# A change to a kernel

A Trainium2 kernel in raw Bass. Each change is traced through the code before it is run; then its result is given, and at the end why.

## The inputs

The reference program's inputs, by name, type and shape:

~~~text
x: float32 [8, 256, 512]
ctx_2048: float32 [8, 256, 512]
mask_BxS2_bk0: bool [8, 256]
L0_attn_q_weight: float32 [512, 512]
L0_attn_k_weight: float32 [512, 512]
L0_attn_v_weight: float32 [512, 512]
L0_attn_o_weight: float32 [512, 512]
L0_attn_q_bias: float32 [512]
L0_attn_k_bias: float32 [512]
L0_attn_v_bias: float32 [512]
L0_attn_o_bias: float32 [512]
L0_ffn_Wg: float32 [1408, 512]
L0_ffn_Wu: float32 [1408, 512]
L0_ffn_Wd: float32 [512, 1408]
L0_ffn_Wr: float32 [8, 512]
L0_ffn_Ag: float32 [8, 16, 512]
L0_ffn_Bg: float32 [8, 1408, 16]
L0_ffn_Au: float32 [8, 16, 512]
L0_ffn_Bu: float32 [8, 1408, 16]
L0_ffn_Ad: float32 [8, 16, 1408]
L0_ffn_Bd: float32 [8, 512, 16]
L1_attn_Wq: float32 [512, 512]
L1_attn_bq: float32 [512]
L1_attn_Wk: float32 [512, 512]
L1_attn_bk: float32 [512]
L1_attn_Wv: float32 [512, 512]
L1_attn_bv: float32 [512]
L1_attn_Wo: float32 [512, 512]
L1_attn_bo: float32 [512]
L1_xattn_ssm_kernel: float32 [32, 512]
L1_xattn_D: float32 [32]
L1_ffn_w1: float32 [2048, 512]
L1_ffn_b1: float32 [2048]
L1_ffn_ln_g: float32 [2048]
L1_ffn_ln_b: float32 [2048]
L1_ffn_w2: float32 [512, 2048]
L1_ffn_b2: float32 [512]
~~~

## The kernel

This version passes the check below. Parts that the changes do not touch are left out, as marked.

~~~python
from contextlib import ExitStack
import numpy as np
import concourse.bass as bass
from concourse import mybir
F32 = mybir.dt.float32
F32R = mybir.dt.float32r
BF16 = mybir.dt.bfloat16
ALU = mybir.AluOpType
ACT = mybir.ActivationFunctionType
AX = mybir.AxisListType
P = 128
B, T, D = 8, 256, 512
N = B * T
KT = D // P
CHUNK = 64
NC = N // CHUNK
# ... lines 17 to 23 left out
DFF, FT = 1408, 11
E_, R_ = 8, 16
INNER, IT = 2048, 16
SH, SD = 32, 8
TB = T // P
class Chain:
    def __init__(self, engine, sem, i=None, per=0):
        self.engine, self.sem, self.i, self.per, self.n = engine, sem, i, per, 0
# ... lines 32 to 37 left out
class Maker:
    def __init__(self, nc, ctx):
        self.nc, self.ctx = nc, ctx
    def sb(self, name, shape, dt=F32, side="left"):
        return self.ctx.enter_context(self.nc.sbuf_tensor(name, shape, dt, side=side))
    def ps(self, name, shape, dt=F32):
        return self.ctx.enter_context(self.nc.psum_tensor(name, shape, dt))
# ... lines 45 to 55 left out
        mk = Maker(nc, ctx)
# ... lines 57 to 59 left out
        wide = mk.sb("a0_wt", [P, 3, KT, D])
# ... lines 61 to 64 left out
        offset = mk.sb("a0_offset", [P, 2])
# ... lines 66 to 86 left out
        s_ = {n: sem(f"a0_{n}") for n in names}
        got_w = [sem(f"a0_got_w{w}") for w in range(4)]
        got_x = [sem(f"a0_got_x{k}") for k in range(KT)]
# ... lines 90 to 309 left out
def attention0_core(nc, io, sem, keep):
    HALF = HEADS0 // 2
    SLOTS = HALF // 2
    NS = 2 * B
    RING = 3
# ... lines 315 to 343 left out
        mk = Maker(nc, ctx)
# ... lines 345 to 399 left out
                def add(s, w):
                    b, f0 = s // 2, s % 2 * F2
                    pool.wait_ge(ring_read, ring_at["qkv"[w], s] + 1)
                    yv = y[:, w, :, :].rearrange("p f (c t) -> p f c t", t=CHUNK)
                    cb = keep["cb"][:, w, f0:f0 + F2, b * CB_:(b + 1) * CB_]
                    pool.tensor_tensor(yv, yv, cb.unsqueeze(3).broadcast_to([P, F2, CB_, CHUNK]), ALU.add
                                       ).then_inc(y_added, 1)
# ... lines 407 to 612 left out
def attention0_finish(nc, io, sem, keep):
    NT = N // P
    RING, RR = 4, 8
    SPAN = KT * NC
    held = ExitStack()
    xt = Maker(nc, held).sb("x_rows1", [P, NT, D], side="right")
    keep["rows1"].update(held=held, rows=xt)
    with ExitStack() as ctx:
        mk = Maker(nc, ctx)
        wide = mk.sb("a2_wide", [P, KT, D])
        beta = mk.sb("a2_beta", [P, KT])
        winv = mk.sb("a2_winv", [P, KT])
# ... lines 625 to 648 left out
        stats = mk.sb("a2_stats", [P, NT, 10])
# ... lines 650 to 655 left out
        s_ = {n: sem(f"a2_{n}") for n in names}
        got_x = [sem(f"a2_got_x{b}") for b in range(B)]
# ... lines 658 to 721 left out
                dve.tensor_scalar(pdiag[:, :], keep["ident"][0:NC, 0:NC], peak[:, :], None, ALU.mult).then_inc(s_["pdiag_ready"], 1)
# ... lines 723 to 746 left out
                ch.step(dve.tensor_tensor(tdiag[:, :], tinv[0:NC, :], keep["ident"][0:NC, 0:NC], ALU.mult))
# ... lines 748 to 850 left out
def attention0(nc, io, sem, keep):
    with ExitStack() as ctx:
        mk = Maker(nc, ctx)
        keep["rows1"] = {}
        own = dict(keep, ws=mk.sb("ws", [P, 4 * KT]), unit=mk.sb("unit", [P, NC]),
# ... lines 856 to 861 left out
        attention0_prepare(nc, io, sem, own)
        attention0_core(nc, io, sem, own)
        attention0_finish(nc, io, sem, own)
STAGES = [attention0]
def constants(nc, ctx):
    mk = Maker(nc, ctx)
    keep = dict(ident=mk.sb("ident", [P, P]), identb=mk.sb("identb", [P, P], BF16),
                neghalf=mk.sb("neghalf", [P, 1]))
    made = ctx.enter_context(nc.semaphore("identity_made"))
    with nc.Block() as block:
        @block.gpsimd
        def _(pool):
            pool.memset(keep["ident"][:, :], 0.0).then_inc(made, 1)
# ... lines 875 to 878 left out
            pool.tensor_copy(keep["identb"][:, :], keep["ident"][:, :]).then_inc(made, 1)
# ... lines 880 to 882 left out
def cross_attention(nc, io, sem, keep):
    NT = N // P
    CT, RAW, HALF = 3, 5, DFF // 2
    xt = keep["rows1"]["rows"]
    CUT = ((0, 6), (6, FT))
    ER = E_ * R_
    BLOCKED = 1e30
    held = ExitStack()
    fix = Maker(nc, held)
    keep["experts"] = own = dict(
        held=held, wg=[fix.sb(f"f_wg{h}", [P, KT, DFF], F32R) for h in range(2)],
# ... lines 894 to 902 left out
    with keep["rows1"]["held"], ExitStack() as ctx:
        mk = Maker(nc, ctx)
# ... lines 905 to 914 left out
        factor = mk.sb("c_factor", [P, NT])
        prob = mk.sb("c_prob", [P, 2, T])
# ... lines 917 to 929 stand in the diff
        piece_in = [sem(f"c_piece_in{u}") for u in range(RAW)]
        def staged(n):
            kind, a, c = PIECES[n]
            wide = {"a": KT * ER, "t": P * (CUT[c][1] - CUT[c][0])}.get(kind, HALF)
            return raw[:, n % RAW, 0:wide]
        def parts(n):
            kind, a, c = PIECES[n]
            if kind in "gu":
                return [own["w" + kind][h][:, a, c * HALF:(c + 1) * HALF] for h in range(2)]
            if kind == "a":
                return [own["wa"][h][:, a, :, :].rearrange("p k e -> p (k e)") for h in range(2)]
            return [own["ad"][h][:, CUT[c][0]:CUT[c][1], :].rearrange("p f e -> p (f e)") for h in range(2)]
        with nc.Block() as block:
            @block.sync
            def _(sp):
                def load_x(b):
                    if b >= CT:
                        sp.wait_ge(s_["added"], TB * (b - CT + 1))
                    sp.dma_start(ct[:, b % CT, :, :], io["ctx"][b * T:(b + 1) * T, :].rearrange("(n p) f -> p n f", p=P)
                                 ).then_inc(got_x[b % CT], 16)
                    sp.dma_start(cf[:, b % CT, :, :], io["ctxFM"].rearrange("(k p) t -> p k t", p=P)[:, :, b * T:(b + 1) * T]
                                 ).then_inc(got_x[b % CT], 16)
                def load_piece(n):
                    kind, a, c = PIECES[n]
                    if n >= RAW:
                        sp.wait_ge(s_["w_low"], n - RAW + 1)
                    dst = staged(n)
                    if kind in "gu":
                        src = io["WgT" if kind == "g" else "WuT"][a * P:(a + 1) * P, c * HALF:(c + 1) * HALF]
                    elif kind == "a":
                        src, dst = io["AuT" if a else "AgT"].rearrange("(k p) e -> p k e", p=P), dst.rearrange("p (k e) -> p k e", e=ER)
                    else:
                        src = io["AdT"].rearrange("(f p) e -> p f e", p=P)[:, CUT[c][0]:CUT[c][1], :]
                        dst = dst.rearrange("p (f e) -> p f e", e=ER)
                    sp.dma_start(dst, src).then_inc(piece_in[n % RAW], 16)
# ... lines 965 to 967 left out
                load_x(2)
                for n in range(RAW):
# ... lines 970 to 984 stand in the diff
                        inverse_roots(pool, stats, n, s_["var_ready"], n + 1, s_["root_ready"], keep)
            @block.tensor
            def _(pe):
                for s in range(NT + 3):
                    n = s
                    if n < NT:
                        if n >= 2:
                            pe.wait_ge(s_["xf_ready"], n - 1)
                        for k in range(KT):
                            last = pe.transpose(pxf[n % 2][:, k * P:(k + 1) * P], xt[:, n, k * P:(k + 1) * P],
# ... lines 995 to 997 left out
                    if 0 <= n < NT:
                        pe.wait_ge(s_["xf_ready"], n + 1)
                        pe.wait_ge(got_x[n // TB % CT], 32 * (n // TB // CT + 1))
# ... lines 1001 to 1007 left out
                    if 0 <= n < NT:
                        pe.wait_ge(s_["pt_ready"], n + 1)
                        if n >= 2:
                            pe.wait_ge(s_["added"], n - 1)
# ... lines 1012 to 1025 left out
            def _(act):
                for s in range(NT + 6):
                    n = s
                    if n < NT:
# ... lines 1030 to 1032 left out
                        act.activation(xf[:, n % 2, :, :], pxf[n % 2][:, :].rearrange("p (k t) -> p k t", k=KT),
                                       ACT.Copy).then_inc(s_["xf_ready"], 1)
                    n = s - 1
                    if 0 <= n < NT:
# ... lines 1037 to 1039 left out
                        act.activation(prob[:, n % 2, :], score[:, n % 2, :], ACT.Exp, bias=negmax[:, n:n + 1],
                                       accum_out=rowsum[:, n:n + 1]).then_inc(s_["exp_done"], 1)
# ... lines 1042 to 1105 left out
                            dve.tensor_tensor(parts(n)[1], staged(n), parts(n)[0], ALU.subtract).then_inc(s_["w_low"], 1)
STAGES.append(cross_attention)
def expert_feedforward(nc, io, sem, keep):
    ER = E_ * R_
    SCALING = 2.0
    NS = B * FT
    WR, BR, XT = 2, 3, 3
# ... lines 1113 to 1117 left out
    for step in range(-1, B + 1):
# ... lines 1119 to 1125 left out
    own = keep["experts"]
    wg, wu, wa, ad, bd, wr = (own[n] for n in ("wg", "wu", "wa", "ad", "bd", "wr"))
    with own["held"], ExitStack() as ctx:
        mk = Maker(nc, ctx)
# ... lines 1130 to 1132 left out
        xt = mk.sb("f_xt", [P, XT, TB, D])
# ... lines 1134 to 1139 left out
        weigh = mk.sb("f_weigh", [P, 2, 2, T])
# ... lines 1141 to 1149 left out
        stats = mk.sb("f_stats", [P, TB, 10])
        gu = [mk.ps(f"f_gu{n}", [P, 2, T]) for n in range(3)]
        pout = [mk.ps(f"f_pout{n}", [P, 512]) for n in range(TB)]
        pt = [mk.ps(f"f_pt{n}", [P, 512]) for n in range(2)]
# ... lines 1154 to 1162 left out
        s_ = {n: sem(f"f_{n}") for n in names}
        gu_done = [sem(f"f_gu_done_{n}") for n in CHOICES]
        got_entry = [sem(f"f_got_entry{u}") for u in range(2)]
        got_x = [sem(f"f_got_x{u}") for u in range(XT)]
        stored = [sem(f"f_stored{u}") for u in range(XT)]
        def rows(name, b):
            return io[name][b * T:(b + 1) * T, :].rearrange("(n p) f -> p n f", p=P)
        with nc.Block() as block:
# ... lines 1171 to 1207 left out
                def turn_x(b, q):
                    claim(f"x{q}", b)
                    pe.wait_ge(got_x[b % XT], 16 * (b // XT + 1))
                    for k in range(KT):
                        last = pe.transpose(misc[:, k * P:(k + 1) * P], xt[:, b % XT, q, k * P:(k + 1) * P], keep["ident"][:, :])
                    last.then_inc(s_["x_turned"], 1)
# ... lines 1214 to 1338 left out
                def store_x(b):
                    act.wait_ge(s_["x_ready"], (b + 1) * TB)
                    act.dma_start(rows("x3", b), xt[:, b % XT, :, :]).then_inc(stored[b % XT], 16)
# ... lines 1342 to 1439 left out
            def _(dve):
# ... lines 1441 to 1461 left out
                def route_choose(k):
                    src = 1 + k
# ... lines 1464 to 1601 left out
def attention1(nc, io, sem, keep):
    G = GROUPS1
    PR = G // 2
    RING = 4
    XT = 4
    STEPS = range(-2, B)
    PIECES = 2 * KT
    SUMMED = {(0, 0): 0, (0, 1): 1, (0, 2): 2, (1, 0): 3, (1, 1): 4, (1, 2): 5, (2, 0): 6, (2, 1): 7}
    MEANS_IN, SCALE_IN = 3, 3
# ... lines 1611 to 1618 stand in the diff
    def real(b):
        return 0 <= b < B
    def owner(step, item):
        return step + (0 if item[0] == "o" else 2 if item[0] == "x" else 1)
    ring_at = {}
    for step in STEPS:
# ... lines 1625 to 1627 left out
    with ExitStack() as ctx:
        mk = Maker(nc, ctx)
        w = [mk.sb(f"d_w{h}", [P, 4, KT, D], F32R) for h in range(2)]
        staging = mk.sb("d_staging", [P, 2, KT, D])
# ... lines 1632 to 1638 stand in the diff
        low = mk.sb("d_low", [P, 2, 2, KT, T], F32R)
        v = mk.sb("d_v", [P, 2, TB, D])
        ones = mk.sb("d_ones", [P, HD1])
# ... lines 1642 to 1650 left out
        stats = mk.sb("d_stats", [P, B, TB, 8])
        wq = mk.sb("d_wq", [P, 2, INNER], BF16)
        offset = mk.sb("d_offset", [P, 2])
        wsum = mk.sb("d_wsum", [P, PIECES])
        wall = mk.sb("d_wall", [P, PIECES])
        ring = [mk.ps(f"d_ring{n}", [P, 512]) for n in range(RING)]
        st = mk.ps("d_st", [P, 2, TB, T])
        pav = [mk.ps(f"d_pav{n}", [P, 2, T]) for n in range(2)]
        names = ("rows_in", "w_high", "w_split", "made", "ring_done", "ring_read", "xh_done", "high_done", "sT_done", "exp_done",
                 "av_done", "av_steps", "feat_done", "fh_done", "fl_done", "orow_added", "tail_steps", "var_ready",
                 "eps_added", "root_ready", "x_ready", "wsum_ready", "wall_ready", "wmean_steps", "winv_ready", "w_scaled",
                 "w_clamped", "w_ready")
        s_ = {n: sem(f"d_{n}") for n in names}
        piece_in = [sem(f"d_piece_in{n}") for n in range(2)]
# ... lines 1665 to 1670 stand in the diff
            def _(sp):
                def load_x(b):
                    sp.dma_start(xt[:, b, :, :], io["x3"][b * T:(b + 1) * T, :].rearrange("(n p) f -> p n f", p=P)
                                 ).then_inc(got_x[b % XT], 16)
                def load_piece(m):
                    if m < 2:
                        sp.wait_ge(s_["w_split"], m + 3)
                    elif m < PIECES + 2:
# ... lines 1679 to 1684 left out
                    else:
                        sp.dma_start(wraw[:, m % 2, :].rearrange("p (j o) -> p j o", o=D),
                                     io["w2"].rearrange("(k j p) o -> k p j o", p=P, k=KT)[k]).then_inc(got_w[m % 2], 16)
# ... lines 1688 to 1693 stand in the diff
                        sp.wait_ge(s_["w_split"], n - 1)
                    sp.dma_start(staging[:, n % 2, :, :], io[f"W1{name}"].rearrange("(k p) o -> p k o", p=P)
                                 ).then_inc(piece_in[n % 2], 16)
# ... lines 1697 to 1704 left out
                for b in range(B):
# ... lines 1706 to 1708 left out
                    if b > SCALE_IN:
                        for c in (2 * (b - SCALE_IN - 1), 2 * (b - SCALE_IN - 1) + 1):
                            send_piece(c)
                            if c + 2 < PIECES:
# ... lines 1713 to 1720 stand in the diff
                for step in STEPS:
                    if step == MEANS_IN:
                        pool.wait_ge(s_["wsum_ready"], PIECES)
                        pool.partition_all_reduce(wall[:, :], wsum[:, :], P, bass.bass_isa.ReduceOp.add).then_inc(s_["wall_ready"], 1)
                    b = step + 1
                    if real(b):
                        pool.wait_ge(s_["ring_read"], ring_at["x1", b] + 1)
                        for q in range(TB):
                            pool.tensor_tensor(xt[:, b, q, :], xt[:, b, q, :], orow[:, :], ALU.add
                                               ).then_inc(s_["orow_added"], 1)
                    b = step
                    if real(b):
                        for q in range(TB):
# ... lines 1734 to 1738 left out
                            pool.tensor_tensor(stats[:, b, q, 1:2], stats[:, b, q, 0:1], keep["neghalf"][:, :], ALU.pow
                                               ).then_inc(s_["root_ready"], 1)
            @block.tensor
            def _(pe):
                def claim(item, b):
                    n = ring_at[item, b]
                    if n >= RING:
                        pe.wait_ge(s_["ring_read"], n - RING + 1)
                    return ring[n % RING]
                def turn_x(b, q):
                    dst = claim(f"x{q}", b)
                    pe.wait_ge(got_x[b % XT], 16 * (b // XT + 1))
                    for k in range(KT):
                        last = pe.transpose(dst[:, k * P:(k + 1) * P], xt[:, b, q, k * P:(k + 1) * P], keep["ident"][:, :])
                    last.then_inc(s_["ring_done"], 1)
                def project(b, wi, half):
                    dst = claim("qk"[wi] + str(half), b)
# ... lines 1756 to 1767 left out
                def project_v(b, q):
                    dst, m = claim(f"v{q}", b), 0
# ... lines 1770 to 1776 left out
                def scores(b, pr):
                    if pr == 0:
                        pe.wait_ge(s_["ring_read"], ring_at["k1", b] + 1)
                    dst = [claim(f"s{pr}{e}", b) for e in range(2)]
                    for q in range(TB):
                        cols = slice(q * P, (q + 1) * P)
                        for m, (qs, ks) in enumerate(((high, high), (high, low), (low, high))):
                            for e in range(2):
                                rows = slice(e * HD1, (e + 1) * HD1)
# ... lines 1786 to 1789 left out
                def turned_scores(b, pr):
# ... lines 1791 to 1795 left out
                    for t in range(TB):
                        cols = slice(t * P, (t + 1) * P)
                        for m, (ks, qs) in enumerate(((high, high), (low, high), (high, low))):
                            for e in range(2):
                                rows = slice(e * HD1, (e + 1) * HD1)
                                pe.matmul(st[:, e, t, :], ks[rows, b % 2, 1, pr, cols], qs[rows, b % 2, 0, pr, :],
                                          start=(m == 0), stop=False)
                        for e in range(2):
                            rows = slice(e * HD1, (e + 1) * HD1)
# ... lines 1805 to 1820 left out
                def outputs(b, q):
                    dst, m = claim(f"o{q}", b), 0
# ... lines 1823 to 1830 left out
                def turn_max(b):
                    dst = claim("max", b)
# ... lines 1833 to 1837 left out
                for step in STEPS:
                    now, nxt, far = real(step), real(step + 1), real(step + 2)
# ... lines 1840 to 1944 left out
            def _(dve):
# ... lines 1946 to 2004 left out
                dve.tensor_tensor(which[:, :], keep["ident"][:, 0:PR], keep["ident"][:, HD1:HD1 + PR], ALU.add
                                  ).then_inc(s_["made"], 1)
# ... lines 2007 to 2012 left out
                for step in STEPS:
                    now, nxt, far = real(step), real(step + 1), real(step + 2)
# ... lines 2015 to 2061 left out
                    if nxt:
                        n = ring_at["max", step + 1]
                        dve.wait_ge(s_["ring_done"], n + 1)
                        dve.tensor_copy(nmaxT[:, :], ring[n % RING][:, 0:T]).then_inc(s_["ring_read"], 1)
                    if step == -2:
                        split(2)
                    if step == -1:
# ... lines 2069 to 2111 stand in the diff
            at = planes[:, u, t, DIAG:SD, :, :]
# ... lines 2113 to 2226 stand in the diff
                    return ap.rearrange("p (d b i) -> p d b i", d=DIAG, i=SD)
                def products(h):
                    u = h % 2
# ... lines 2230 to 2280 stand in the diff
    NT = N // P
    GT = 4
    NG = NT // GT
# ... lines 2284 to 2286 left out
    own = keep["ternary"]
    wmean, winv = own["wmean"], own["winv"]
# ... lines 2289 to 2300 left out
    with own["held"], ExitStack() as ctx:
        mk = Maker(nc, ctx)
# ... lines 2303 to 2312 left out
        xt = own["rows"]
        xq = mk.sb("g_xq", [P, 2, D])
        junk = mk.sb("g_junk", [P, 2, INNER], BF16)
# ... lines 2316 to 2335 left out
        stats = mk.sb("g_stats", [P, NT, 10])
# ... lines 2337 to 2345 left out
        s_ = {n: sem(f"g_{n}") for n in names}
        stored = sem("g_stored")
        def tiles(g):
            return slice(g * GT, (g + 1) * GT)
        with nc.Block() as block:
            @block.sync
            def _(sp):
                sp.dma_start(brow[:, :], io["b1"].broadcast_to([4, INNER])).then_inc(s_["b1_in"], 16)
                for k in range(KT):
                    sp.dma_start(w1[:, k, :], io["ternary"][k]).then_inc(s_["got_w1"], 16)
                sp.dma_start(gain[:, :], io["lng"].broadcast_to([P, INNER])).then_inc(s_["gain_in"], 16)
                sp.dma_start(shift[:, :], io["lnb"].broadcast_to([P, INNER])).then_inc(s_["shift_in"], 16)
                for k in range(KT):
                    sp.dma_start(w2[:, k * 4:(k + 1) * 4, :], io["ternary"][KT + k].rearrange("p (j o) -> p j o", o=D)
                                 ).then_inc(s_["got_w2"], 16)
# ... lines 2361 to 2367 stand in the diff
                ch = Chain(pool, s_["ms_steps"])
                def root(row, n, length, done):
                    ch.step(pool.tensor_scalar(row[:, n + 1:n + 2], row[:, n:n + 1], 1.0 / length, EPS, ALU.mult, ALU.add))
                    pool.tensor_tensor(row[:, n + 2:n + 3], row[:, n + 1:n + 2], keep["neghalf"][:, :], ALU.pow).then_inc(done, 1)
                for s in STEPS:
# ... lines 2373 to 2379 left out
                    if t is not None:
                        pool.wait_ge(s_["q1_ready"], t + 1)
                        if t >= 4:
                            pool.wait_ge(s_["shifted"], t - 3)
                        if t == 0:
                            pool.wait_ge(s_["b2_in"], 16)
                        pool.tensor_tensor(xt[:, t, :], xt[:, t, :], b2[:, :], ALU.add).then_inc(s_["b2_added"], 1)
# ... lines 2387 to 2399 left out
            def _(act):
# ... lines 2401 to 2406 left out
                def gelu(t):
                    act.wait_ge(s_["silu_done"], t + 1)
                    act.activation(ha[:, t % 3, :], ha[:, t % 3, :], ACT.Gelu, accum_out=hs[:, t, 0:1]).then_inc(s_["gelu_done"], 1)
                act.wait_ge(s_["consts"], 4)
                for s in STEPS:
                    g = group_at(s, 3)
                    if g is not None:
# ... lines 2414 to 2416 left out
                        if g == 0:
                            act.wait_ge(s_["b1_in"], 16)
                            act.activation(bhigh[:, :], brow[:, :], ACT.Copy).then_inc(s_["bhigh_ready"], 1)
# ... lines 2420 to 2428 left out
                    if t is not None:
                        act.wait_ge(s_["mean_ready"], t + 1)
                        act.activation(junk[:, 0, :], ha[:, t % 3, :], ACT.Square, bias=hs[:, t, 1:2],
                                       accum_out=hs[:, t, 2:3]).then_inc(s_["var1"], 1)
                    t = tile_at(s, 0)
                    if t is not None:
# ... lines 2435 to 2437 left out
                        act.activation(q1f[:, t % 2, :, :], pq1[:, :].rearrange("p (k t) -> p k t", k=KT), ACT.Identity,
                                       bias=minus[:, :]).then_inc(s_["turn_read"], 1)
# ... lines 2440 to 2518 left out
            def _(dve):
# ... lines 2520 to 2550 left out
                dve.tensor_tensor(takes[:, 0:1], keep["ident"][0:4, 1:2], keep["ident"][0:4, 3:4], ALU.add).then_inc(s_["consts"], 1)
# ... lines 2552 to 2554 left out
                for s in STEPS:
# ... lines 2556 to 2565 left out
                        dve.scalar_tensor_tensor(y, y, hs[:, t, 4:5], shift[:, :], ALU.mult, ALU.add).then_inc(s_["shifted"], 1)
# ... lines 2567 to 2569 left out
                        dve.tensor_scalar(hs[:, t, 1:2], hs[:, t, 0:1], -1.0 / INNER, None, ALU.mult).then_inc(s_["mean_ready"], 1)
# ... lines 2571 to 2593 left out
                    if t is not None:
                        dve.wait_ge(s_["shifted"], t + 1)
# ... lines 2596 to 2598 left out
                    if t is not None:
# ... lines 2600 to 2602 left out
                        dve.scalar_tensor_tensor(x, pout[:, :], row2[:, t, 6:7], x, ALU.mult, ALU.add).then_inc(s_["added"], 1)
                        dve.wait_ge(s_["added"], t + 1)
# ... lines 2605 to 2607 left out
                    if t is not None:
                        row, y = row2[:, t, :], hc[:, t % 4, :]
# ... lines 2610 to 2612 left out
                        dve.tensor_scalar(y, y, row[:, 7:8], ROUND, ALU.mult, ALU.add).then_inc(s_["q2_ready"], 1)
# ... lines 2614 to 2621 left out
def layouts(inputs):
    a = {k: np.asarray(v) for k, v in inputs.items()}
    cont = np.ascontiguousarray
    x = a["x"].reshape(N, D)
    ctx = a["ctx_2048"].reshape(N, D)
# ... lines 2627 to 2634 left out
    out["WgT"], out["WuT"], out["WdT"], out["WrT"] = (cont(f[k].T) for k in ("Wg", "Wu", "Wd", "Wr"))
    out["AgT"] = cont(f["Ag"].reshape(E_ * R_, D).T)
    out["AuT"] = cont(f["Au"].reshape(E_ * R_, D).T)
    out["Bg"] = cont(f["Bg"].transpose(0, 2, 1).reshape(E_ * R_, DFF))
    out["Bu"] = cont(f["Bu"].transpose(0, 2, 1).reshape(E_ * R_, DFF))
    out["AdT"] = cont(f["Ad"].reshape(E_ * R_, DFF).T)
    out["Bd"] = cont(f["Bd"].transpose(0, 2, 1).reshape(E_ * R_, D))
    for w in "qkvo":
        out[f"W1{w}"] = a[f"L1_attn_W{w}"]
    out["b1qk"] = cont(np.stack([a[f"L1_attn_b{w}"] for w in "qk"]).reshape(2, KT, P).transpose(2, 0, 1))
# ... lines 2645 to 2651 stand in the diff
    out["b1"] = a["L1_ffn_b1"].reshape(1, INNER)
    out["lng"] = a["L1_ffn_ln_g"].reshape(1, INNER)
    out["lnb"] = a["L1_ffn_ln_b"].reshape(1, INNER)
    out["b2"] = a["L1_ffn_b2"].reshape(1, D)
    return out
def program(nc, io, stages=STAGES):
    with ExitStack() as ctx:
        keep = constants(nc, ctx)
        for stage in stages:
            used = []
            def sem(name):
                used.append(nc.alloc_semaphore(name=name))
                return used[-1]
# ... lines 2665 to 2667 left out
def kernel(**inputs):
# ... lines 2669 to 2671 left out
    arrays, io = {}, {}
    for name, a in layouts(inputs).items():
        arrays[f"in_{name}"] = a
        io[name] = nc.dram_tensor(f"in_{name}", a.shape, mybir.dt.from_np(a.dtype), kind="ExternalInput").ap()
    for name, (shape, dt) in SCRATCH.items():
        io[name] = nc.dram_tensor(name, shape, dt, kind="Internal").ap()
    io["x6"] = nc.dram_tensor("out", [N, D], F32, kind="ExternalOutput").ap()
# ... lines 2679 to 2681 left out
~~~

## The check

Each version is built for the chip and then run in the instruction-level simulator with its race detector on. The run must end, and the outputs must be finite and agree with the reference within bounds. A version can fail by a data race, a semaphore race, a deadlock, NaN or inf, wrong values, a read of memory that it has not written, or a refusal by the build. The simulator fills memory that was never written with NaN and refuses most reads of bytes that still belong to an earlier tile.

## Change 1, to the kernel above

~~~diff
--- before.py
+++ after.py
@@ -917,13 +917,15 @@
         probT = mk.sb("c_probT", [P, 2, TB, P])
         stats = mk.sb("c_stats", [P, NT, 10])
         raw = mk.sb("c_raw", [P, RAW, 6 * P])
+        lags = mk.sb("c_lags", [SH, P + D])
+        skip = mk.sb("c_skip", [SH, 1])
         pxf = [mk.ps(f"c_pxf{i}", [P, 512]) for i in range(2)]
         psc = [mk.ps(f"c_psc{i}", [P, 512]) for i in range(2)]
         ppt = [mk.ps(f"c_ppt{i}", [P, 512]) for i in range(2)]
         pout = [mk.ps(f"c_pout{i}", [P, 512]) for i in range(2)]
         names = ("got_mask", "got_small", "mask_made", "mask_steps", "xf_done", "xf_ready", "sc_done", "score_steps", "max_ready",
                  "exp_done", "pt_done", "pt_ready", "out_done", "added", "steps", "var_ready", "root_ready", "x_ready",
-                 "w_high", "w_low")
+                 "w_high", "w_low", "got_taps", "skip_added", "taps_out")
         s_ = {n: sem(f"c_{n}") for n in names}
         got_x = [sem(f"c_got_x{u}") for u in range(CT)]
         stored = sem("c_stored")
@@ -970,15 +972,22 @@
                     load_piece(n)
                 sp.dma_start(own["bd"][:, :], io["Bd"]).then_inc(s_["got_small"], 16)
                 sp.dma_start(own["wr"][:, :, :], io["WrT"].rearrange("(k p) e -> p k e", p=P)).then_inc(s_["got_small"], 16)
+                sp.dma_start(lags[:, :], io["taps"]).then_inc(s_["got_taps"], 16)
+                sp.dma_start(skip[:, :], io["skip"].rearrange("o h -> h o")).then_inc(s_["got_taps"], 16)
                 for s in range(NT):
                     if s % 2 == 0 and CT <= s // 2 + 1 < B:
                         load_x(s // 2 + 1)
                     for n in pieces_of(s):
                         if n + RAW < NP:
                             load_piece(n + RAW)
+                sp.wait_ge(s_["skip_added"], 1)
+                sp.dma_start(io["lags"], lags[:, :]).then_inc(s_["taps_out"], 16)
                 sp.wait_ge(s_["got_small"], 32)
+                sp.wait_ge(s_["taps_out"], 16)
             @block.gpsimd
             def _(pool):
+                pool.wait_ge(s_["got_taps"], 32)
+                pool.tensor_tensor(lags[:, P:P + 1], lags[:, P:P + 1], skip[:, :], ALU.add).then_inc(s_["skip_added"], 1)
                 for s in range(NT + 5):
                     n = s - 4
                     if 0 <= n < NT:
@@ -1611,8 +1620,7 @@
     held = ExitStack()
     fix = Maker(nc, held)
     wmean, winv = fix.sb("g_wmean", [P, 2]), fix.sb("g_winv", [P, 2])
-    rows = fix.sb("x_rows", [P, B * TB, D])
-    keep["ternary"] = dict(held=held, wmean=wmean, winv=winv, rows=rows)
+    keep["ternary"] = dict(held=held, wmean=wmean, winv=winv)
     SCALE = G ** -0.5
     ITEMS = ("q0", "q1", "k0", "k1", "v0", "v1", "s00", "s01", "s10", "s11", "o0", "s20", "s21", "s30", "s31", "x0", "x1",
              "o1", "max")
@@ -1632,7 +1640,7 @@
         beta = mk.sb("d_beta", [P, 2, KT])
         vrow = mk.sb("d_vrow", [P, D])
         orow = mk.sb("d_orow", [P, D])
-        xt = rows[:, :, :].rearrange("p (b q) f -> p b q f", q=TB)
+        xt = mk.sb("d_x", [P, B, TB, D])
         xh = mk.sb("d_xh", [P, KT, T], F32R)
         xl = mk.sb("d_xl", [P, KT, T], F32R)
         high = mk.sb("d_high", [P, 2, 2, KT, T], F32R)
@@ -1665,6 +1673,7 @@
         got_x = [sem(f"d_got_x{u}") for u in range(XT)]
         got_w = [sem(f"d_got_w{u}") for u in range(2)]
         sent_w = [sem(f"d_sent_w{u}") for u in range(2)]
+        stored = sem("d_stored")
         wraw = staging[:, :, :, :].rearrange("p n k o -> p n (k o)")
         with nc.Block() as block:
             @block.sync
@@ -1688,6 +1697,9 @@
                 def send_piece(c):
                     sp.wait_ge(s_["w_ready"], c + 1)
                     sp.dma_start(io["ternary"][c], wq[:, c % 2, :]).then_inc(sent_w[c % 2], 16)
+                def store_x(b, q):
+                    sp.wait_ge(s_["x_ready"], b * TB + q + 1)
+                    sp.dma_start(io["x4"][(b * TB + q) * P:(b * TB + q + 1) * P, :], xt[:, b, q, :]).then_inc(stored, 16)
                 load_x(0)
                 for n, name in enumerate("qkvo"):
                     if n >= 2:
@@ -1713,8 +1725,14 @@
                                 load_piece(PIECES + c + 2)
                     if b + XT < B:
                         load_x(b + XT)
+                    if b >= 1:
+                        for q in range(TB):
+                            store_x(b - 1, q)
+                for q in range(TB):
+                    store_x(B - 1, q)
                 for u in range(2):
                     sp.wait_ge(sent_w[u], 16 * KT)
+                sp.wait_ge(stored, 16 * B * TB)
             @block.gpsimd
             def _(pool):
                 pool.wait_ge(s_["rows_in"], 48)
@@ -2069,43 +2087,44 @@
                         split(3)
                 normal(B - 1, 1)
 STAGES.append(attention1)
+def by_heads(ap, n):
+    return ap.rearrange("(b h i) f -> h b i f", b=B, i=2 * SD)[n]
 def long_convolution(nc, io, sem, keep):
     NT = N // P
     DIAG = SD // 2 + 1
     FAR = SD // 2 - 1
     WIDE = SD + SD // 2
     BS = B * SD
-    RING = 6
-    BACK = 6
+    RING = 5
+    CR, QR, ZR = 3, 3, 2
+    own_rows = Maker(nc, keep["ternary"]["held"]).sb("x_rows", [P, NT, D])
+    keep["ternary"]["rows"] = rows = own_rows
     with ExitStack() as ctx:
         mk = Maker(nc, ctx)
-        cx = mk.sb("e_cx", [P, KT, B, SH, WIDE])
-        qx = mk.sb("e_qx", [P, KT, B, SH, WIDE])
-        zf = mk.sb("e_zf", [P, KT, N])
-        skip = mk.sb("e_skip", [SH, 1])
-        lags = mk.sb("e_lags", [SH, P + D])
-        toep = mk.sb("e_toep", [P, 3, D])
+        cx = mk.sb("e_cx", [P, CR, KT, B, 2, WIDE])
+        qx = mk.sb("e_qx", [P, QR, KT, B, 2, WIDE])
+        zf = mk.sb("e_zf", [P, ZR, KT, B, 2, SD])
+        toep = mk.sb("e_toep", [P, CR, 2, D])
         kv = mk.sb("e_kv", [P, 2, DIAG, KT, BS])
         planes = mk.sb("e_planes", [P, 2, KT, SD, B, WIDE])
+        junk = mk.sb("e_junk", [P, 2, D])
         stats = mk.sb("e_stats", [P, NT, 6])
         py = [mk.ps(f"e_py{n}", [P, 512]) for n in range(RING)]
-        pt = [mk.ps(f"e_pt{n}", [P, 512]) for n in range(2)]
-        rows = keep["ternary"]["rows"]
-        names = ("got_taps", "skip_added", "taps_out", "x_turned", "q_ready", "c_ready", "c_copied", "kv_ready", "q_taken", "y_done",
-                 "z_ready", "z_wrapped", "z_added", "add_steps", "z_turned", "added", "mean_ready", "square_ready",
-                 "root_steps", "root_ready", "x_ready")
+        pc = mk.ps("e_pc", [P, 2, KT * BS])
+        px = mk.ps("e_px", [P, 512])
+        pz = mk.ps("e_pz", [P, 512])
+        names = ("x_turned", "q_ready", "c_ready", "kv_ready", "y_done", "z_ready", "z_wrapped", "z_added", "add_steps", "z_turned",
+                 "added", "mean_ready", "square_ready", "root_steps", "root_ready", "x_ready")
         s_ = {n: sem(f"e_{n}") for n in names}
-        got_c = [sem(f"e_got_c{k}") for k in range(KT)]
-        got_t = [sem(f"e_got_t{u}") for u in range(3)]
+        got_c = [sem(f"e_got_c{u}") for u in range(CR)]
+        got_t = [sem(f"e_got_t{u}") for u in range(CR)]
+        got_x = [sem(f"e_got_x{u}") for u in range(4)]
         def every(h, first, diagonals):
-            at = cx[:, 0, :, h, first:]
-            return bass.AP(tensor=at.tensor, offset=at.offset, ap=[at.ap[0], [1, diagonals], [SH * WIDE, KT * B], [1, SD]])
-        def shifted(t, wide, h, diagonals):
-            at = wide[:, t, :, h, :]
-            return bass.AP(tensor=at.tensor, offset=at.offset, ap=[at.ap[0], [1, diagonals], [SH * WIDE, B], [1, SD]])
-        def still(t, wide, h, diagonals):
-            at = wide[:, t, :, h, :]
-            return bass.AP(tensor=at.tensor, offset=at.offset, ap=[at.ap[0], [0, diagonals], [SH * WIDE, B], [1, SD]])
+            at = cx[:, h // 2 % CR, 0, :, h % 2, first:]
+            return bass.AP(tensor=at.tensor, offset=at.offset, ap=[at.ap[0], [1, diagonals], [2 * WIDE, KT * B], [1, SD]])
+        def query(t, h, step, diagonals):
+            at = qx[:, h // 2 % QR, t, :, h % 2, :]
+            return bass.AP(tensor=at.tensor, offset=at.offset, ap=[at.ap[0], [step, diagonals], [2 * WIDE, B], [1, SD]])
         def own(u, t):
             return planes[:, u, t, 0:DIAG, :, 0:SD]
         def moved(u, t):
@@ -2113,114 +2132,137 @@
             return bass.AP(tensor=at.tensor, offset=at.offset + 1, ap=[at.ap[0], [B * WIDE + 1, FAR], [WIDE, B], [1, SD]])
         def some(u, first, last):
             return planes[:, u, :, first:last, :, :].rearrange("p t d b i -> p t (d b) i")[:, :, :, 0:SD]
-        def wide_queries(n):
-            heads = slice(n % 2 * 16, n % 2 * 16 + 16)
-            near, far = (qx[:, :, n // 2, heads, part] for part in (slice(0, SD), slice(SD, WIDE)))
-            return near, far, py[n % RING][:, :].rearrange("p (k s i) -> p k s i", k=KT, i=SD)
         with nc.Block() as block:
             @block.sync
             def _(sp):
-                def taps(h):
-                    row = io["lags"][h:h + 1, :]
-                    window = bass.AP(tensor=row.tensor, offset=row.offset + 1, ap=[[1, P], [1, D]])
-                    sp.dma_start(toep[:, h % 3, :], window).then_inc(got_t[h % 3], 16)
-                sp.dma_start(lags[:, :], io["taps"]).then_inc(s_["got_taps"], 16)
-                sp.dma_start(skip[:, :], io["skip"].rearrange("o h -> h o")).then_inc(s_["got_taps"], 16)
-                for k in range(KT):
-                    sp.dma_start(zf[:, k, :], io["ctxRev"][k * P:(k + 1) * P, :]).then_inc(got_c[k], 16)
-                    if k == 0:
-                        sp.wait_ge(s_["skip_added"], 1)
-                        sp.dma_start(io["lags"], lags[:, :]).then_inc(s_["taps_out"], 16)
-                    else:
-                        sp.wait_ge(s_["taps_out"], 16)
-                        taps(k - 1)
-                for h in range(3, SH):
-                    sp.wait_ge(s_["y_done"], (h - 2) * KT)
-                    taps(h)
+                def contexts(n):
+                    if n >= CR:
+                        sp.wait_ge(s_["kv_ready"], 2 * (n - CR) + 2)
+                    sp.dma_start(cx[:, n % CR, :, :, :, :].rearrange("p k b h w -> p (k b h w)"), io["ctxRev"][n]
+                                 ).then_inc(got_c[n % CR], 16)
+                def taps(n):
+                    if n >= CR:
+                        sp.wait_ge(s_["y_done"], (2 * (n - CR) + 2) * KT)
+                    row = io["lags"][2 * n:2 * n + 1, :]
+                    window = bass.AP(tensor=row.tensor, offset=row.offset + 1, ap=[[1, P], [P + D, 2], [1, D]])
+                    sp.dma_start(toep[:, n % CR, :, :], window).then_inc(got_t[n % CR], 16)
+                def tokens(n):
+                    if n >= 4:
+                        sp.wait_ge(s_["x_turned"], n - 3)
+                    sp.dma_start(rows[:, n, :], by_heads(io["x4"], n)).then_inc(got_x[n % 4], 16)
+                for n in range(NT):
+                    contexts(n)
+                    taps(n)
+                    tokens(n)
             @block.gpsimd
             def _(pool):
-                pool.wait_ge(s_["got_taps"], 32)
-                pool.tensor_tensor(lags[:, P:P + 1], lags[:, P:P + 1], skip[:, :], ALU.add).then_inc(s_["skip_added"], 1)
                 ch = Chain(pool, s_["add_steps"])
-                pool.wait_ge(s_["c_copied"], 2 * KT)
-                for h in range(SH):
-                    u = h % 2
+                def sums(h):
+                    u, n = h % 2, h // 2
                     pool.wait_ge(s_["z_wrapped"], (h + 1) * FAR)
                     ch.step(pool.tensor_tensor(some(u, 0, 4), some(u, 0, 4), some(u, 4, 8), ALU.add))
                     ch.step(pool.tensor_tensor(some(u, 0, 2), some(u, 0, 2), some(u, 2, 4), ALU.add))
-                    pool.tensor_tensor(zf[:, :, :].rearrange("p t (b s) -> p t b s", b=B)[:, :, :, h * SD:(h + 1) * SD],
-                                       some(u, 0, 1), some(u, 1, 2), ALU.add).then_inc(s_["z_added"], 1)
-                for n in range(NT):
+                    if n >= ZR and h % 2 == 0:
+                        pool.wait_ge(s_["z_turned"], n - ZR + 1)
+                    pool.tensor_tensor(zf[:, n % ZR, :, :, h % 2, :], some(u, 0, 1), some(u, 1, 2), ALU.add
+                                       ).then_inc(s_["z_added"], 1)
+                def root(n):
                     pool.wait_ge(s_["square_ready"], n + 1)
                     pool.tensor_scalar(stats[:, n, 3:4], stats[:, n, 2:3], 1.0 / D, EPS, ALU.mult, ALU.add
                                        ).then_inc(s_["root_steps"], 1)
                     pool.wait_ge(s_["root_steps"], n + 1)
                     pool.tensor_tensor(stats[:, n, 4:5], stats[:, n, 3:4], keep["neghalf"][:, :], ALU.pow
                                        ).then_inc(s_["root_ready"], 1)
+                for n in range(NT):
+                    sums(2 * n)
+                    if n >= 2:
+                        root(n - 2)
+                    sums(2 * n + 1)
+                root(NT - 2)
+                root(NT - 1)
             @block.scalar
             def _(act):
-                for n in range(NT):
-                    if n % 4 != 3:
-                        act.wait_ge(s_["x_turned"], n + 1)
-                        near, far, src = wide_queries(n)
-                        act.activation(near, src, ACT.Copy).then_inc(s_["q_ready"], 1)
-                        act.activation(far, src[:, :, :, 0:WIDE - SD], ACT.Copy).then_inc(s_["q_ready"], 1)
+                def queries(n):
+                    act.wait_ge(s_["x_turned"], n + 1)
+                    if n >= QR:
+                        act.wait_ge(s_["z_ready"], (2 * (n - QR) + 2) * KT)
+                    src = px[:, :].rearrange("p (s i) -> p s i", i=SD)
+                    dst = qx[:, n % QR, :, :, :, :].rearrange("p k b h w -> p (k b h) w")
+                    act.activation(dst[:, :, 0:SD], src, ACT.Copy).then_inc(s_["q_ready"], 1)
+                    act.activation(dst[:, :, SD:WIDE], src[:, :, 0:WIDE - SD], ACT.Copy).then_inc(s_["q_ready"], 1)
                 def put(h):
+                    n = h // 2
+                    if h % 2 == 0:
+                        act.wait_ge(got_c[n % CR], 16 * (n // CR + 1))
                     if h >= 2:
                         act.wait_ge(s_["kv_ready"], h - 1)
-                    else:
-                        act.wait_ge(s_["c_copied"], 2 * KT)
-                    act.activation(pt[h % 2][:, 0:KT * BS].rearrange("p (n i) -> p n i", i=SD), every(h, 0, 1)[:, 0, :, :],
+                    act.activation(pc[:, h % 2, :].rearrange("p (n i) -> p n i", i=SD), every(h, 0, 1)[:, 0, :, :],
                                    ACT.Copy).then_inc(s_["c_ready"], 1)
-                put(0)
-                put(1)
-                for h in range(SH):
-                    if h + 2 < SH:
-                        put(h + 2)
+                def wraps(h):
                     act.wait_ge(s_["z_ready"], (h + 1) * KT)
                     for d in range(1, FAR + 1):
                         plane = planes[:, h % 2, :, DIAG - 1 + d, :, :]
                         act.activation(plane[:, :, :, 0:d], plane[:, :, :, SD:SD + d], ACT.Copy).then_inc(s_["z_wrapped"], 1)
-                act.wait_ge(s_["z_added"], SH)
+                def square(n):
+                    act.wait_ge(s_["mean_ready"], n + 1)
+                    act.activation(junk[:, n % 2, :], rows[:, n, :], ACT.Square, bias=stats[:, n, 1:2],
+                                   accum_out=stats[:, n, 2:3]).then_inc(s_["square_ready"], 1)
+                put(0)
+                put(1)
+                queries(0)
+                queries(1)
                 for n in range(NT):
-                    act.wait_ge(s_["mean_ready"], n + 1)
-                    act.activation(planes[:, 0, :, :, :, :].rearrange("p t d b i -> p (t d b i)")[:, n % 4 * D:(n % 4 + 1) * D],
-                                   rows[:, n, :], ACT.Square, bias=stats[:, n, 1:2],
-                                   accum_out=stats[:, n, 2:3]).then_inc(s_["square_ready"], 1)
+                    if n + 1 < NT:
+                        put(2 * n + 2)
+                    if n + 2 < NT:
+                        queries(n + 2)
+                    wraps(2 * n)
+                    if n + 1 < NT:
+                        put(2 * n + 3)
+                    wraps(2 * n + 1)
+                    if n >= 1:
+                        square(n - 1)
+                square(NT - 1)
             @block.tensor
             def _(pe):
-                for n in range(NT):
-                    m = n - RING
-                    if m >= 0 and m % 4 == 3:
-                        pe.wait_ge(s_["q_taken"], 2 * (m // 4 + 1))
-                    elif m >= 0:
-                        pe.wait_ge(s_["q_ready"], 2 * (m - m // 4 + 1))
+                def turn_x(n):
+                    pe.wait_ge(got_x[n % 4], 16 * (n // 4 + 1))
+                    if n >= 1:
+                        pe.wait_ge(s_["q_ready"], 2 * n)
                     for k in range(KT):
-                        last = pe.transpose(py[n % RING][:, k * P:(k + 1) * P], rows[:, n, k * P:(k + 1) * P],
+                        last = pe.transpose(px[:, k * P:(k + 1) * P], rows[:, n, k * P:(k + 1) * P], keep["ident"][:, :])
+                    last.then_inc(s_["x_turned"], 1)
+                def turn_z(n):
+                    pe.wait_ge(s_["z_added"], 2 * n + 2)
+                    if n >= 1:
+                        pe.wait_ge(s_["added"], n)
+                    for k in range(KT):
+                        last = pe.transpose(pz[:, k * P:(k + 1) * P], zf[:, n % ZR, k, :, :, :].rearrange("p b h i -> p (b h i)"),
                                             keep["ident"][:, :])
-                    last.then_inc(s_["x_turned"], 1)
-                pe.wait_ge(s_["q_ready"], 2 * (NT - NT // 4))
-                pe.wait_ge(s_["q_taken"], 2 * (NT // 4))
-                for h in range(SH):
-                    pe.wait_ge(got_t[h % 3], 16 * (h // 3 + 1))
+                    last.then_inc(s_["z_turned"], 1)
+                def convolve(h):
+                    u = h // 2 % CR
+                    if h % 2 == 0:
+                        pe.wait_ge(got_t[u], 16 * (h // 2 // CR + 1))
                     pe.wait_ge(s_["kv_ready"], h + 1)
                     for t in range(KT):
                         n = h * KT + t
                         if n >= RING:
                             pe.wait_ge(s_["z_ready"], n - RING + 1)
                         for j in range(t + 1):
-                            last = pe.matmul(py[n % RING][:, 0:DIAG * BS], toep[:, h % 3, (t - j) * P:(t - j + 1) * P],
+                            last = pe.matmul(py[n % RING][:, 0:DIAG * BS], toep[:, u, h % 2, (t - j) * P:(t - j + 1) * P],
                                              kv[:, h % 2, :, j, :], start=(j == 0), stop=(j == t))
                         last.then_inc(s_["y_done"], 1)
-                pe.wait_ge(s_["z_ready"], SH * KT)
-                pe.wait_ge(s_["z_added"], SH)
+                turn_x(0)
+                turn_x(1)
                 for n in range(NT):
-                    if n >= BACK:
-                        pe.wait_ge(s_["added"], n - BACK + 1)
-                    for k in range(KT):
-                        last = pe.transpose(py[n % BACK][:, k * P:(k + 1) * P], zf[:, k, n * P:(n + 1) * P],
-                                            keep["ident"][:, :])
-                    last.then_inc(s_["z_turned"], 1)
+                    convolve(2 * n)
+                    if n + 2 < NT:
+                        turn_x(n + 2)
+                    convolve(2 * n + 1)
+                    if n >= 1:
+                        turn_z(n - 1)
+                turn_z(NT - 1)
             @block.vector
             def _(dve):
                 def pairs(ap):
@@ -2230,51 +2272,47 @@
                     dve.wait_ge(s_["c_ready"], h + 1)
                     if h >= 2:
                         dve.wait_ge(s_["y_done"], (h - 1) * KT)
-                    c = pt[u][:, 0:KT * BS].rearrange("p (n i) -> p n i", i=SD)
+                    c = pc[:, u, :].rearrange("p (n i) -> p n i", i=SD)
                     dve.tensor_tensor(kv[:, u, :, :, :].rearrange("p d t (b i) -> p d (t b) i", i=SD),
                                       c.unsqueeze(1).broadcast_to([P, DIAG, KT * B, SD]), every(h, 0, DIAG), ALU.mult
                                       ).then_inc(s_["kv_ready"], 1)
-                for k in range(KT):
-                    dve.wait_ge(got_c[k], 16)
-                    src = zf[:, k, :].rearrange("p (b s i) -> p (b s) i", b=B, i=SD)
-                    dst = cx[:, k, :, :, :].rearrange("p b s i -> p (b s) i")
-                    dve.tensor_copy(dst[:, :, 0:SD], src).then_inc(s_["c_copied"], 1)
-                    dve.tensor_copy(dst[:, :, SD:WIDE], src[:, :, 0:WIDE - SD]).then_inc(s_["c_copied"], 1)
-                    dve.wait_ge(s_["x_turned"], 4 * k + 4)
-                    near, far, src = wide_queries(4 * k + 3)
-                    dve.tensor_copy(near, src).then_inc(s_["q_taken"], 1)
-                    dve.tensor_copy(far, src[:, :, :, 0:WIDE - SD]).then_inc(s_["q_taken"], 1)
-                dve.wait_ge(s_["c_copied"], 2 * KT)
-                products(0)
-                dve.wait_ge(s_["q_ready"], 2 * (NT - NT // 4))
-                dve.wait_ge(s_["q_taken"], 2 * (NT // 4))
-                for h in range(SH):
-                    u = h % 2
-                    if h + 1 < SH:
-                        products(h + 1)
+                def weigh(h):
+                    u, n = h % 2, h // 2
+                    if h % 2 == 0:
+                        dve.wait_ge(s_["q_ready"], 2 * n + 2)
                     if h >= 2:
                         dve.wait_ge(s_["z_added"], h - 1)
                     for t in range(KT):
-                        n = h * KT + t
-                        dve.wait_ge(s_["y_done"], n + 1)
-                        y = pairs(py[n % RING][:, 0:DIAG * BS])
-                        dve.tensor_tensor(own(u, t), y, shifted(t, qx, h, DIAG), ALU.mult)
-                        dve.tensor_tensor(moved(u, t), y[:, 1:1 + FAR], still(t, qx, h, FAR), ALU.mult
+                        i = h * KT + t
+                        dve.wait_ge(s_["y_done"], i + 1)
+                        y = pairs(py[i % RING][:, 0:DIAG * BS])
+                        dve.tensor_tensor(own(u, t), y, query(t, h, 1, DIAG), ALU.mult)
+                        dve.tensor_tensor(moved(u, t), y[:, 1:1 + FAR], query(t, h, 0, FAR), ALU.mult
                                           ).then_inc(s_["z_ready"], 1)
+                def add(n):
+                    dve.wait_ge(s_["z_turned"], n + 1)
+                    x = rows[:, n, :]
+                    dve.tensor_tensor_reduce(x, pz[:, :], x, 1.0, 0.0, ALU.add, ALU.add, stats[:, n, 0:1]).then_inc(s_["added"], 1)
+                    dve.wait_ge(s_["added"], n + 1)
+                    dve.tensor_scalar(stats[:, n, 1:2], stats[:, n, 0:1], -1.0 / D, None, ALU.mult).then_inc(s_["mean_ready"], 1)
                 def finish(n):
                     dve.wait_ge(s_["root_ready"], n + 1)
                     x = rows[:, n, :]
                     dve.tensor_scalar(x, x, stats[:, n, 1:2], stats[:, n, 4:5], ALU.add, ALU.mult).then_inc(s_["x_ready"], 1)
+                products(0)
                 for n in range(NT):
-                    dve.wait_ge(s_["z_turned"], n + 1)
-                    x = rows[:, n, :]
-                    dve.tensor_tensor_reduce(x, py[n % BACK][:, :], x, 1.0, 0.0, ALU.add, ALU.add, stats[:, n, 0:1]
-                                             ).then_inc(s_["added"], 1)
-                    dve.wait_ge(s_["added"], n + 1)
-                    dve.tensor_scalar(stats[:, n, 1:2], stats[:, n, 0:1], -1.0 / D, None, ALU.mult).then_inc(s_["mean_ready"], 1)
-                    if n >= 2:
-                        finish(n - 2)
+                    products(2 * n + 1)
+                    weigh(2 * n)
+                    if n >= 3:
+                        finish(n - 3)
+                    if n + 1 < NT:
+                        products(2 * n + 2)
+                    weigh(2 * n + 1)
+                    if n >= 1:
+                        add(n - 1)
+                finish(NT - 3)
                 finish(NT - 2)
+                add(NT - 1)
                 finish(NT - 1)
 STAGES.append(long_convolution)
 def ternary_feedforward(nc, io, sem, keep):
@@ -2361,7 +2399,7 @@
                 sp.dma_start(b2[:, :], io["b2"].broadcast_to([P, D])).then_inc(s_["b2_in"], 16)
                 for t in range(NT):
                     sp.wait_ge(s_["x_ready"], t + 1)
-                    sp.dma_start(io["x6"][t * P:(t + 1) * P, :], xt[:, t, :]).then_inc(stored, 16)
+                    sp.dma_start(by_heads(io["x6"], t), xt[:, t, :]).then_inc(stored, 16)
                 sp.wait_ge(stored, 16 * NT)
             @block.gpsimd
             def _(pool):
@@ -2645,7 +2683,8 @@
     out["b1v"] = a["L1_attn_bv"].reshape(1, D)
     out["bo1"] = a["L1_attn_bo"].reshape(1, D)
     out["taps"] = cont(np.pad(a["L1_xattn_ssm_kernel"], ((0, 0), (P, 0))))
-    out["ctxRev"] = cont(ctx.T.reshape(KT, P, N)[:, ::-1, :].reshape(D, N))
+    rev = ctx.T.reshape(KT, P, B, SH // 2, 2, SD)[:, ::-1].transpose(3, 1, 0, 2, 4, 5)
+    out["ctxRev"] = cont(np.concatenate([rev, rev[..., :SD // 2]], axis=-1).reshape(SH // 2, P, KT * B * 2 * (SD + SD // 2)))
     out["skip"] = a["L1_xattn_D"].reshape(1, SH)
     out["w1"] = cont(a["L1_ffn_w1"].T)
     out["w2"] = cont(a["L1_ffn_w2"].T)
~~~

### Trace

1. The hunks, in order.
- cross_attention: new SBUF `lags` [32, 640] and `skip` [32, 1]; semaphores `got_taps`, `skip_added`, `taps_out`; two loads, a Pool add and a store to `io["lags"]`, moved out of long_convolution.
- attention1: `x_rows` leaves `held`; `xt` becomes the local `d_x`; semaphore `stored`; `store_x` writes `io["x4"]`.
- long_convolution: `by_heads`; `x_rows` is allocated on `held`; rings `cx` and `toep` (CR=3), `qx` (QR=3), `zf` (ZR=2); new `junk`; PSUM `py` ×5, `pc`, `px`, `pz`; all engine loops rebuilt per head pair.
- ternary_feedforward: the store goes through `by_heads(io["x6"], t)`.
- layouts: `ctxRev` becomes [16, 128, 768].

2. cross_attention. `pool.wait_ge(s_["got_taps"], 32)` needs both DMAs complete. SP issues them after the first `RAW` pieces and before the `s` loop; `load_piece(n)` waits only for `n >= RAW`. Can SP block on Pool before them? `load_x(2)` has `b < CT` and does not wait. Lines 965 to 967 are left out. The store follows `skip_added >= 1`, and SP ends on `taps_out >= 16`. The growth is about 2.5 KiB per partition; the total cannot be formed.

3. attention1. `store_x(b, q)` waits `x_ready >= b*2+q+1`, from 1 up to 16, and SP ends on `stored >= 256`, the full count of 16 DMAs. The increments of `x_ready` and the `SCRATCH` entry for `x4` are left out. `d_x` has the same 32 KiB as the old `x_rows`.

4. PSUM count. `py` takes 5 banks, `px` 1, `pz` 1. SD is 8 (`SH, SD = 32, 8`), so BS = 64, DIAG = 5, FAR = 3, WIDE = 12 and `KT * BS` = 256. `pc` is [128, 2, 256] fp32 = 2048 bytes, exactly one bank. The total is 8 banks and fits. `pc[:, 0, :]` is bytes 0 to 1023 and `pc[:, 1, :]` bytes 1024 to 2047 of the same bank, on all 128 partitions. Before the change the two slots were `pt[0]` and `pt[1]`, separate banks.

5. Who touches `pc`? ACT writes `pc[:, h % 2, :]` in `put(h)`, after `got_c` (even h) and `kv_ready >= h - 1` (h ≥ 2). DVE reads `pc[:, u, :]` in `products(h)`, after `c_ready >= h + 1` and `y_done >= (h - 1) * KT` (h ≥ 2).
- ACT starts `put(0)`, `put(1)`. `put(1)` has odd h below 2, so it has no wait at all.
- DVE starts `products(0)`, waiting only `c_ready >= 1`, raised when `put(0)` completes.
- `put(1)` then writes slot 1 while `products(0)` may read slot 0. Does any wait separate them? `products(0)` does not wait for `c_ready >= 2`, and `put(1)` does not wait for `kv_ready >= 1`.
- Middle trip: `put(9)` waits `kv_ready >= 8`, so `products(7)` is done. Its other preceding wait, in `wraps(6)`, is `z_ready >= 28`, raised by `weigh(6)`. DVE then runs `finish(0)` and `products(8)`, which reads slot 0 while `put(9)` writes slot 1.
- Last trip: `put(31)` follows `wraps(28)`, and DVE's `products(30)` follows `weigh(28)` in the same way.

The Trainium skill, "PSUM — Partial Sum Buffer", states that two different engines on one bank and quadrant at once raise a collision error, also on disjoint columns, and that guarding goes by bank and quadrant, not by address. The ACT write and the DVE read are unordered from the first head on: a PSUM bank conflict.

6. `px` and `pz`. `turn_x(n)` waits `q_ready >= 2n`, so both copies of `queries(n-1)` have left `px`; `queries(n)` waits `x_turned >= n + 1`. `turn_z(n)` waits `added >= n`, and `add(n)` waits `z_turned >= n + 1`. One engine holds each bank at a time. `py[n % 5]` is reclaimed at `z_ready >= n - 4`; that increment sits on the second multiply only, and the skill's PSUM page gives the VectorE queue as strict FIFO, so the first read started ahead of it.

7. Ring reuse.
- `contexts(3)` waits `kv_ready >= 2`: `products(1)` is done, and it waited for `put(1)`, so both readers of slot 0 are finished.
- `products(h)` reads `cx` without `got_c`; it is ordered through `c_ready`, since ACT waited on `got_c` before `put`.
- `taps(3)` waits `y_done >= 8`, heads 0 and 1 complete.
- `tokens(4)` waits `x_turned >= 1`, which follows PE's wait `got_x[0] >= 16`, so the semaphore carries one DMA at a time.
- `queries(3)` waits `z_ready >= 8`, the end of `weigh(1)`.
- `sums(4)` waits `z_turned >= 1` before refilling `zf` slot 0; `sums(5)` follows on the same queue.
- `weigh(h)` waits `z_added >= h - 1` for `planes[:, u]`.
- `square(n)` rewrites `junk[:, n % 2]`. `square(2)` waits `mean_ready >= 3`, from `add(2)` in DVE trip 3, which follows `finish(0)`, `root(0)` and `square(0)`. `square(15)` against `square(13)` is covered by `finish(13)` before `add(15)`.

8. Cycles? DVE trip 0: `products(1)`, `weigh(0)` (needs `queries(0)`, `convolve(0)`), `products(2)` (needs `put(2)`, which needs `kv_ready >= 1` and `contexts(1)`), `weigh(1)`. PE: `convolve(1)` at n = 5 needs `z_ready >= 1` from `weigh(0)`; `turn_x(2)` before it needs `queries(1)`. ACT's `queries(2)` needs `turn_x(2)`, issued after `convolve(0)`. In trip n, `add(n-1)` needs `turn_z(n-1)`, which follows `convolve(2n+1)` and needs `sums(2n-1)`. Pool's `root(n-2)` needs `square(n-2)` from ACT trip n-1, after `add(n-2)`. At the tail, `finish(14)` needs `root(14)`, `square(14)` and `add(14)` from trip 15. SP's `contexts(n)` needs `products(2n-5)`, well behind. Every wait points to earlier work.

9. Layout. `by_heads` gives h = 2048 / (8 × 16) = 16 tiles, each [8, 16, 512], so partition b×16 + i. After the transpose, column b×16 + head×8 + i matches `(k b h)` with `i=SD` in `queries`, and `(b h i)` in `turn_z`. `ctxRev` after the transpose is (pair, p, k, b, 2, 8), extended to 12: 4×8×2×12 = 768, matching `cx`. The largest read in `every` is 4 + 7 = 11, below 12. The `taps` window for n = 15 ends at row 31, offset 1 + 127 + 511 = 639, the last element. The printed lines do not show whether the builder accepts a three-dimensional DRAM side against `rows[:, n, :]`.

10. Weighing. The ring waits, the cycle check and the layouts close. The build questions (`x4` in `SCRATCH`, the space in cross_attention, the `by_heads` DMA shape) rest on unseen lines. The one fault shown by printed lines is the shared bank of `pc`: `put(1)` and `products(0)` are unordered on every schedule, at the start of long_convolution. The forecast is a data race by PSUM bank conflict; a pass remains possible if the detector compares bytes only.

Verdict before the run: it fails with a data race (chance of passing: 22 in 100).

### Result

The version failed with a data race.

~~~text
PsumBankConflict: PSUM bank conflict (core 0): DVE READ(e_pc) and the earlier Activation WRITE(e_pc) both use PSUM bank 5, partitions 0-31, and nothing orders them: the earlier instruction is Activation instruction #1192 and engine DVE is only synchronized with Activation instructions through #1191.
Prior Instruction I-21434 : ACT Activation out=[dt.float32@e_pc_set+256:[[512, 128], [1, 256]]] in=[dt.float32@e_cx_set+12:[[2304, 128], [24, 32], [1, 8]], 0, 1, 0] func=ActivationFunctionType.Copy  update:S[e_c_ready]++1
Current Instruction I-22417 : DVE TensorTensor wait:S[e_c_ready]>=1 out=[dt.float32@e_kv_set:[[2560, 128], [1, 1280]]] in=[dt.float32@e_pc_set:[[512, 128], [0, 5], [1, 256]], dt.float32@e_cx_set:[[2304, 128], [1, 5], [24, 32], [1, 8]]] op=AluOpType.mult  update:S[e_kv_ready]++1
~~~

## Trying a fix

Step 5 found this fault. Activation #1192 writes `e_pc` at +256, so it is `put(1)`; the DVE read, waiting `c_ready` >= 1, is `products(0)`, covered only through #1191. Each `put(h)` must follow `products(h - 1)`: one stricter wait keeps the eight-bank layout and `RING`.

~~~diff
--- before.py
+++ after.py
@@ -2195,6 +2195,6 @@
                     if h % 2 == 0:
                         act.wait_ge(got_c[n % CR], 16 * (n // CR + 1))
-                    if h >= 2:
-                        act.wait_ge(s_["kv_ready"], h - 1)
+                    if h >= 1:
+                        act.wait_ge(s_["kv_ready"], h)
                     act.activation(pc[:, h % 2, :].rearrange("p (n i) -> p n i", i=SD), every(h, 0, 1)[:, 0, :, :],
                                    ACT.Copy).then_inc(s_["c_ready"], 1)
~~~

`put(h)` now waits until `products(h - 1)` has finished, and `products(h)` waits for `c_ready` >= h + 1, so writes and reads of `pc` alternate. The new risk is a cycle: `put(2n + 3)` needs `products(2n + 2)`, which needs `put(2n + 2)`, `weigh(2n)`, `convolve(2n)` and `finish(n - 3)`, all reachable before it. No memory is added. A later race or wrong values behind the first fault remain possible, but the printed ring waits close. Chance of passing: 84 in 100.

The patched version passed the check.

The run confirms that the patched `put` wait clears the reported conflict and lets the check finish; the patched version was not run on a chip. It cures the fault and keeps the eight-bank layout, giving up the overlap of `put(h)` with `products(h - 1)`. The try's "Each `put(h)` must follow `products(h - 1)`" is too strong: `put(0)` follows none, and the opposite order or separate banks could also part a pair.

## Why change 1 failed

The Trainium skill, "PSUM — Partial Sum Buffer", decides the case: two engines must not access one bank and quadrant at the same time, whatever the addresses. Before the change `put` and `products` could overlap as well, but `pt[0]` and `pt[1]` were separate banks. By that page a chip would be harmed whenever the accesses overlap: a collision error, with wrong reads possible (not run).

The trace in hindsight. Steps 4 and 5 decided it: the bank count of `pc` and the missing order between `put(1)` and `products(0)` both hold.

The result settles step 10's doubt: the detector does not compare bytes only. The build doubts also close, because the version built and ran: the space in cross_attention (step 2), `x4` (step 3) and the `by_heads` DMA shape (step 9). Steps 2 and 3 rested partly on left-out lines. The later pairs in step 5, `put(9)` with `products(8)` and `put(31)` with `products(30)`, follow from the code, but the message does not report them; the wait in the patched version orders them too. Its pass also bears out the ring waits and the cycle check of steps 6 to 8 for the patched version, in which `put` waits for one more product.

To carry over. When a change packs two double-buffer slots into one PSUM tensor, compute whether they share a 2 KiB bank in the same 32-partition quadrant. If they do, check that accesses by different engines are ordered whichever slot each one uses, reads against reads included, starting with the first trips that have no wait.
